# A change to a kernel

A Trainium2 kernel in raw Bass. Each change is traced through the code before it is run; then its result is given, and at the end why.

## The inputs

From the reference program:

~~~python
kernel_name = 'mk_xattn_seq_d4_seqx_r8_47b00c'
~~~

The reference program's inputs, by name, type and shape:

~~~text
x: float32 [16, 56, 256]
ctx_1024: float32 [16, 1500, 128]
pos_1xS: int32 [1, 56]
mask_BxS2_bk0: bool [16, 1500]
mask_BxS_ik0: int32 [16, 56]
L0_xattn_W_mem: float32 [256, 128]
L0_xattn_W_gate: float32 [256, 512]
L0_xattn_b_gate: float32 [256]
L0_xattn_norm_w: float32 [256]
L1_xattn_ln_q_g: float32 [256]
L1_xattn_ln_q_b: float32 [256]
L1_xattn_Wq: float32 [256, 1024]
L1_xattn_Wkv: float32 [128, 2048]
L1_xattn_Wo: float32 [1024, 256]
L1_xattn_attn_gate: float32 [1]
L1_xattn_ln_ff_g: float32 [256]
L1_xattn_ln_ff_b: float32 [256]
L1_xattn_W1: float32 [256, 1024]
L1_xattn_W2: float32 [1024, 256]
L1_xattn_ff_gate: float32 [1]
L2_xattn_ln_in_w: float32 [256]
L2_xattn_ln_post_attn_w: float32 [256]
L2_xattn_ln_post_cross_w: float32 [256]
L2_xattn_v_qkv: float32 [256, 768]
L2_xattn_l_qkv: float32 [256, 768]
L2_xattn_v_dense: float32 [256, 256]
L2_xattn_l_dense: float32 [256, 256]
L2_xattn_cq_w: float32 [256, 128]
L2_xattn_ckv_w: float32 [128, 256]
L2_xattn_cdense_w: float32 [128, 256]
L2_xattn_v_gate: float32 [256, 688]
L2_xattn_v_up: float32 [256, 688]
L2_xattn_v_down: float32 [688, 256]
L2_xattn_l_gate: float32 [256, 688]
L2_xattn_l_up: float32 [256, 688]
L2_xattn_l_down: float32 [688, 256]
L3_xattn_ln_q_g: float32 [256]
L3_xattn_ln_q_b: float32 [256]
L3_xattn_Wq: float32 [256, 1024]
L3_xattn_Wkv: float32 [128, 2048]
L3_xattn_Wo: float32 [1024, 256]
L3_xattn_attn_gate: float32 [1]
L3_xattn_ln_ff_g: float32 [256]
L3_xattn_ln_ff_b: float32 [256]
L3_xattn_W1: float32 [256, 1024]
L3_xattn_W2: float32 [1024, 256]
L3_xattn_ff_gate: float32 [1]
~~~

## The kernel

This version passes the check below. Parts that the changes do not touch are left out, as marked.

~~~python
import numpy as np
import concourse.bass as bass
from concourse import mybir
from concourse.alu_op_type import AluOpType as ALU
from contextlib import ExitStack
F32 = mybir.dt.float32
F32R = mybir.dt.float32r
BF16 = mybir.dt.bfloat16
U8 = mybir.dt.uint8
I32 = mybir.dt.int32
ACT = mybir.ActivationFunctionType
AX = mybir.AxisListType
B, S, D, C, KEYS = 16, 56, 256, 128, 1500
PAD = 64
NT = B * PAD // 128
HEADS = 16
HQ = HEADS * S
RT = HQ // 128
KP, KT = 125, 12
CH = 3
CHK = KEYS // CH
DH = 64
INNER = HEADS * DH
FF = 4 * D
HD2, CHD = 16, 8
II = 688
IT = [(i, min(128, II - i)) for i in range(0, II, 128)]
VECTORS = [f"L{l}_{n}" for l in (1, 3) for n in ("ln_q_g", "ln_q_b", "ln_ff_g", "ln_ff_b")] + [
    "L2_ln_in_w", "L2_ln_post_attn_w", "L2_ln_post_cross_w"]
BIG = 3.3895313892515355e38
HALF = B // 2
class Tally:
    def __init__(self, handle):
        self.handle, self.count = handle, 0
class Point:
    def __init__(self, tally, value, loop=None):
        self.tally, self.value, self.loop = tally, value, loop
class Loop:
    def __init__(self, trips, tallies):
        self.trips, self.at_start, self.per = trips, {s: s.count for s in tallies}, {}
    def close(self):
        for s, c in self.at_start.items():
            self.per[s] = s.count - c
            s.count += (self.trips - 1) * self.per[s]
class Queue:
    def __init__(self, tally, step):
        self.step = step
        self.items, self.stack, self.tally, self.held, self.loop = [], [], tally, [], None
        self.last = None
    def do(self, fn, *waits, tally=None, by=1, quiet=False, apart=False):
        waits = self.held + list(waits)
        self.held = []
        s = None if quiet else (tally or self.tally)
        if s:
            s.count += by
        self.items.append((fn, [w for w in waits if w], s, by, apart))
        p = Point(s, s.count, self.loop) if s else None
        if p:
            self.last = p
        return p
    def wait(self, *points):
        self.held += list(points)
def emit(eng, items, step):
    def write(items, it, loop):
        waited = {}
        for item in items:
            if isinstance(item[0], Loop):
# ... lines 68 to 70 left out
                continue
            fn, waits, s, by, apart = item
            need, on_register = {}, False
            for w in waits:
# ... lines 75 to 82 left out
            for (sig, per), value in need.items():
                if waited.get((sig, per), -1) >= value:
                    continue
                waited[(sig, per)] = value
                eng.wait_ge(sig.handle, it * per + value if per else value)
                on_register = on_register or (per and loop is not None)
            if on_register and apart:
# ... lines 90 to 96 left out
class Program:
    def __init__(self, nc, ctx):
        self.nc, self.ctx, self.tallies = nc, ctx, []
        self.pe, self.act, self.dve, self.pool, self.sp = (
            Queue(self.tally(n), self.tally(n + "_step")) for n in ("s_pe", "s_act", "s_dve", "s_pool", "s_sp"))
        self.queues = [self.pe, self.act, self.dve, self.pool, self.sp]
        self.psum = [ctx.enter_context(nc.psum_tensor(f"bank{i}", [128, 512], F32)) for i in range(8)]
        self.bank_free = [None] * 8
        self.next_bank = 0
    def tally(self, name):
        s = Tally(self.ctx.enter_context(self.nc.semaphore(name)))
        self.tallies.append(s)
        return s
    def sbuf(self, name, width, dt=F32, scope=None):
        return (scope or self.ctx).enter_context(self.nc.sbuf_tensor(name, [128, width], dt))[:, :]
    def join(self, *more):
        last = [q.last for q in self.queues[:4]]
        for q in self.queues[:4]:
            q.wait(*last, *more)
        return last
    def bank(self):
        i = self.next_bank
        self.next_bank = (i + 1) % 8
        return i, self.psum[i], self.bank_free[i]
    def open_loop(self, trips):
        loop = Loop(trips, self.tallies)
        for q in self.queues:
            q.stack.append(q.items)
            q.items, q.loop = [], loop
        return loop
    def close_loop(self, loop):
        loop.close()
        for q in self.queues:
            body, q.items = q.items, q.stack.pop()
            q.items.append((loop, body))
            q.loop = None
def view(ap, dims, **sizes):
    return ap.rearrange(dims, **sizes)
def build(nc, io, out):
    ctx = ExitStack()
    with ctx:
        p = Program(nc, ctx)
        pe, act, dve, pool, sp = p.queues
        X = p.sbuf("x_nat", NT * D).rearrange("p (t d) -> p t d", t=NT)
        QO_flat = p.sbuf("q_and_o", B * HQ)
        QO = QO_flat.rearrange("p (b r) -> p b r", b=B)
        kt_raw = p.sbuf("ctx_T", KEYS)
        kn_raw = p.sbuf("ctx_nat", KT * C)
        mask_raw = p.sbuf("mask_bytes", KEYS, U8)
        value_w = p.sbuf("value_weights", INNER)
        ident = p.sbuf("ident", 128)
        vecs = p.sbuf("vectors", 2 * len(VECTORS))
        gates = p.sbuf("gates", 4)
        mv = p.sbuf("stats", NT * 6).rearrange("p (t s) -> p t s", t=NT)
        mean_var = p.sbuf("mean_var", NT * 2).rearrange("p (t s) -> p t s", t=NT)
        st = p.sbuf("row_stats", 8 * NT).rearrange("p (a t) -> p a t", t=NT)
        expert = p.sbuf("expert", 2 * NT).rearrange("p (a t) -> p a t", t=NT)
        rope = p.sbuf("rope", 2 * HD2)
        causal = p.sbuf("causal", S)
        head8 = p.sbuf("head8", HEADS)
        head16 = p.sbuf("head16", 8)
        mx = p.sbuf("row_max", 2 * 8).rearrange("p (a c) -> p a c", a=2)
        self_st = p.sbuf("self_stats", 3 * 16).rearrange("p (k c) -> p k c", k=3)
        dense = ExitStack()
        XT = p.sbuf("x_T", 4 * B * PAD, scope=dense).rearrange("p (k n) -> p k n", k=4)
        A = p.sbuf("area", 12 * B * PAD, scope=dense)
        W = p.sbuf("weights", 10240, scope=dense)
        small = p.sbuf("small", 640, scope=dense)
        dense.close()
        l0_p_T = [A[:, i * 3072:(i + 1) * 3072].rearrange("p (k c) -> p k c", k=KT) for i in range(2)]
        l0_scores = [A[:, 6144 + i * KEYS:6144 + (i + 1) * KEYS] for i in range(2)]
        l0_zeros = A[:, 9144:9144 + KEYS]
        att = ExitStack()
        def parts(name, width):
            return [[p.sbuf(f"{name}_{part}{i}", width, F32R, scope=att) for i in range(2)]
                    for part in ("high", "low")]
        KTs, KNs, QSs = parts("keys_T", KEYS), parts("keys_nat", KT * C), parts("q_stage", 256)
        PTs = [[x.rearrange("p (k c) -> p k c", k=KT) for x in both] for both in parts("p_T", KT * 256)]
        SB = [p.sbuf(f"scores{i}", KEYS, scope=att) for i in range(2)]
        MB = [p.sbuf(f"mask{i}", KEYS, BF16, scope=att) for i in range(2)]
        att.close()
        s_const = p.tally("s_const")
        s_w = {n: p.tally(f"s_w_{n}") for n in ("l0", "l0b", "l1a", "l1b", "l2a", "l2b", "l3a", "l3b")}
        s_out = p.tally("s_out")
        def load(dst, src, sig, *waits):
            return sp.do(lambda e, it: e.dma_start(dst, src), *waits, tally=sig, by=16)
        def vec(name, k):
            c = 2 * VECTORS.index(name) + k
            return vecs[:, c:c + 1]
        L0W = W[:, 8192:10240]
        w_mem = L0W[:, 0:2 * C].rearrange("p (k c) -> p k c", k=2)
        w_memT = L0W[:, 256:512]
        w_gateT = L0W[:, 512:1536].rearrange("p (k n) -> p k n", k=4)
        b_gate = L0W[:, 1536:1792]
        norm_w = L0W[:, 1792:2048]
        x0T = XT[:, 0:2, :].rearrange("p k (b q) -> p k b q", b=B)
        load(w_mem, io["W_mem"].rearrange("(k p) c -> p k c", p=128), s_w["l0"])
        load(XT[:, 0:2, :], io["xT"], s_w["l0"])
        load(ident, io["ident"], s_w["l0"])
        def gated_names(l):
            return {n: f"L{l}_{n}" for n in ("ln_q_g", "ln_q_b", "ln_ff_g", "ln_ff_b")}
        ctx_rows = io["ctx"].rearrange("b (p k) c -> b p (k c)", p=KP)
        def memory_attention(tag, per_trip, units, groups, q_src, dest, kt_buf, kn_buf, copy_q, peel):
            nb, U, G = per_trip, len(units), len(groups)
            sp.wait(*[q.last for q in p.queues[:4]])
            trips = B // nb
            kt_sig = [p.tally(f"s_{tag}_kt{i}") for i in range(nb)]
            kn_sig = [p.tally(f"s_{tag}_kn{i}") for i in range(nb)]
            s_q = p.tally(f"s_{tag}_q")
            s_sc = p.tally(f"s_{tag}_scores")
            s_mx = p.tally(f"s_{tag}_max")
            s_ex = p.tally(f"s_{tag}_exp")
            s_nm = p.tally(f"s_{tag}_norm")
            s_rc = p.tally(f"s_{tag}_recip")
            s_nx = p.tally(f"s_{tag}_negmax")
            s_tr = p.tally(f"s_{tag}_transposed")
            s_ea = p.tally(f"s_{tag}_evac_act")
            s_ed = p.tally(f"s_{tag}_evac_dve")
            s_pv = p.tally(f"s_{tag}_sums")
            s_ov = p.tally(f"s_{tag}_o_out")
            group_of, col_of = {}, {}
            for g, (us, _, _) in enumerate(groups):
                for n, u in enumerate(us):
                    group_of[u], col_of[u] = g, 128 * n
            last_unit = {b: max(u for u in range(U) for x in units[u] if x[2] == b) for b in range(nb)}
            first_unit = {b: min(u for u in range(U) for x in units[u] if x[2] == b) for b in range(nb)}
            last_group = {b: max(g for g in range(G) for x in groups[g][2] if x[0] == b)
                          for b in range(nb)}
            rows_free = {b: groups[last_group[b]][1][-1] - U for b in range(nb)}
            def trip(depth, drain, carried, loop, index):
                now, missed, first = {}, set(), depth == 0
                def at(name, i):
                    if (name, i) in now:
                        return now[(name, i)]
                    if (name, i) in carried:
                        c = carried[(name, i)]
                        return Point(c.tally, c.value, loop) if loop else c
                    missed.add((name, i))
                    return None
                def loads(b):
                    def batch(it):
                        return index(it) * nb + b
                    scores_done = at("scores", last_unit[b] - U)
                    now[("kt", b)] = sp.do(
                        lambda e, it: e.dma_start(
                            kt_buf(b), io["ctxT"][bass.ds(batch(it), 1)].rearrange("o c k -> (o c) k")),
                        scores_done, tally=kt_sig[b], by=16, apart=True)
                def load_rows(b):
                    def batch(it):
                        return index(it) * nb + b
                    sums_done = at("sums", last_group[b] - G)
                    for lo, hi in ((0, 112), (112, KP)):
                        now[("kn", b)] = sp.do(
                            lambda e, it, lo=lo, hi=hi: e.dma_start(
                                kn_buf(b)[lo:hi, :],
                                ctx_rows[bass.ds(batch(it), 1), lo:hi, :]
                                .rearrange("o p n -> (o p) n")),
                            sums_done, tally=kn_sig[b], by=16, apart=True)
                def stage(b):
                    now[("q", b)] = pool.do(
                        lambda e, it: copy_q(e, b, index(it)),
                        at("scores", last_unit[b] - U), tally=s_q)
                def scores(u):
                    for c in range(CH):
                        for n, (row, m, b, q0) in enumerate(units[u]):
                            now[("scores", u)] = now[("scores%d" % c, u)] = pe.do(
                                lambda e, it, c=c, row=row, m=m, b=b, q0=q0: e.matmul(
                                    p.psum[c][row:row + m, 0:CHK], q_src(b)[:, q0:q0 + m],
                                    kt_buf(b)[:, c * CHK:(c + 1) * CHK], start=True, stop=True),
                                at("kt", b), at("q", b), at("max%d" % c, u - 1),
                                tally=s_sc)
                def maxima(u):
                    for c in range(CH):
                        now[("max", u)] = now[("max%d" % c, u)] = dve.do(
                            lambda e, it, c=c: e.tensor_tensor_reduce(
                                out=l0_scores[u % 2][:, c * CHK:(c + 1) * CHK], in0=p.psum[c][:, 0:CHK],
                                in1=l0_zeros[:, c * CHK:(c + 1) * CHK], scale=1.0, scalar=-BIG,
                                op0=ALU.add, op1=ALU.max, accum_out=mx[:, u % 2, c:c + 1]),
                            at("scores%d" % c, u),
                            at("transposed", u - 2), at("exp", u - 2), tally=s_mx, apart=True)
                    now[("negmax", u)] = dve.do(
                        lambda e, it: e.tensor_reduce(mx[:, u % 2, 3:4], mx[:, u % 2, 0:3], AX.X,
                                                      ALU.max, negate=True),
                        now[("max", u)], tally=s_nx)
                def exponentials(u):
                    now[("exp", u)] = act.do(
                        lambda e, it: e.activation(l0_scores[u % 2], l0_scores[u % 2], ACT.Exp,
                                                   bias=mx[:, u % 2, 3:4],
                                                   accum_out=mx[:, u % 2, 4:5]),
                        at("negmax", u), tally=s_ex)
                def normalise(u):
                    now[("recip", u)] = dve.do(
                        lambda e, it: e.reciprocal(mx[:, u % 2, 5:6], mx[:, u % 2, 4:5]),
                        at("exp", u), tally=s_rc)
                    now[("norm", u)] = dve.do(
                        lambda e, it: e.tensor_scalar(l0_scores[u % 2], l0_scores[u % 2], mx[:, u % 2, 5:6], None,
                                                      ALU.mult),
                        now[("recip", u)], tally=s_nm)
                def transposes(u):
                    for c in range(CH):
                        for k in range(4):
                            x = pe.do(
                                lambda e, it, c=c, k=k: e.transpose(
                                    p.psum[3 + c][0:KP, 128 * k:128 * k + 128],
                                    l0_scores[u % 2][:, (4 * c + k) * KP:(4 * c + k + 1) * KP], ident),
                                at("norm", u), at("evac%d" % c, u - 1),
                                tally=s_tr, quiet=(k < 3))
                        now[("transposed", u)] = now[("transposed%d" % c, u)] = x
                def evacuate(u, c):
                    g = group_of[u % U]
                    gi = g if u >= 0 else g - G
                    dst = l0_p_T[g % 2][0:KP, 4 * c:4 * c + 4, col_of[u % U]:col_of[u % U] + 128]
                    src = p.psum[3 + c][0:KP, :].rearrange("p (k r) -> p k r", k=4)
                    if c < 2:
                        fn, q, s = (lambda e, it: e.copy(dst, src)), act, s_ea
                    else:
                        fn, q, s = (lambda e, it: e.tensor_copy(dst, src)), dve, s_ed
                    now[("evac%d" % c, u)] = q.do(fn, at("transposed%d" % c, u), at("sums", gi - 2),
                                                  tally=s)
                def sums(g, part, parts):
                    us, _, work = groups[g % G]
                    todo = [(k, w) for w in work for k in range(KT)]
                    n = len(todo)
                    for i in range(n * part // parts, n * (part + 1) // parts):
                        k, (b, c0, width, o0) = todo[i]
                        bi, ui = b + (g // G) * nb, us[-1] + (g // G) * U
                        x = pe.do(
                            lambda e, it, k=k, b=b, c0=c0, width=width, o0=o0: e.matmul(
                                p.psum[6 + g % 2][:, o0:o0 + width], kn_buf(b)[0:KP, k * C:(k + 1) * C],
                                l0_p_T[g % 2][0:KP, k, c0:c0 + width], start=(k == 0), stop=(k == KT - 1)),
                            at("kn", bi), at("evac0", ui), at("evac1", ui), at("evac2", ui),
                            at("o_out", g - 2), tally=s_pv, quiet=(i < n - 1))
                    if part == parts - 1:
                        now[("sums", g)] = x
                def o_out(g):
                    work = groups[g % G][2]
                    width = max(o0 + w for _, _, w, o0 in work)
                    back = -(g // G)
                    now[("o_out", g)] = dve.do(
                        lambda e, it: e.tensor_copy(dest(g % G, index(it) - back),
                                                    p.psum[6 + g % 2][:, 0:width]),
                        at("sums", g), tally=s_ov)
                def in_slot(s):
                    for g, (_, slots, _) in enumerate(groups):
                        for n, x in enumerate(slots):
                            for back in range(min(depth, 2) + 1):
                                if x == s + back * U:
                                    yield g - back * G, n, len(slots)
                def out_in_slot(s):
                    for g, (_, slots, _) in enumerate(groups):
                        for back in range(min(depth, 2) + 1):
                            if slots[-1] + 1 == s + back * U:
                                yield g - back * G
                slots_here = max(x[1][-1] for x in groups) + 2 - U if drain else U
                if not drain:
                    for b in range(nb):
                        loads(b)
                        if first or rows_free[b] < 0:
                            load_rows(b)
                for s in range(slots_here):
                    if not drain:
                        for b in range(nb):
                            if first_unit[b] == s:
                                stage(b)
                        scores(s)
                        maxima(s)
                        exponentials(s)
                    for g, part, parts in in_slot(s):
                        if g < 0 or not drain:
                            sums(g, part, parts)
                    for b in range(nb):
                        if not (first or drain) and rows_free[b] == s:
                            load_rows(b)
                    for g in out_in_slot(s):
                        if g < 0 or not drain:
                            o_out(g)
                    if not drain:
                        normalise(s)
                    if (s == 0 and not first) or (s > 0 and not drain):
                        transposes(s - 1)
                        for c in range(CH):
                            evacuate(s - 1, c)
                return now, missed
            def shifted(now):
                size = {"q": nb, "kt": nb, "kn": nb, "sums": G, "o_out": G}
                return {(n, i - size.get(n, U)): v for (n, i), v in now.items()}
            carried = {}
            for j in range(peel):
                before = carried
                now, _ = trip(j, False, carried, None, lambda it, j=j: j)
                carried = {**{(n, i - {"q": nb, "kt": nb, "kn": nb, "sums": G,
                                       "o_out": G}.get(n, U)): v for (n, i), v in before.items()},
                           **shifted(now)}
            loop = p.open_loop(trips - peel)
            now, missed = trip(peel, False, carried, loop, lambda it: it + peel)
            p.close_loop(loop)
            after = shifted(now)
            for key, point in after.items():
                assert key not in missed, key
                if key in carried:
                    assert point.value == carried[key].value + loop.per[point.tally], key
            trip(trips, True, after, None, lambda it: trips)
            p.join()
        raw_free = {"kt": None, "kn": None, "mask": None}
        GROUPS = [[2 * g + n for n in range(2) if 2 * g + n < RT] for g in range((RT + 1) // 2)]
        NG = len(GROUPS)
        def cross_attention(tag, masked):
            nb, U, G, trips = 2, 2 * RT, 2 * NG, B // 2
            s_ktl, s_knl, s_ml = (p.tally(f"s_{tag}_{n}_loaded") for n in ("keysT", "keys", "mask"))
            s_kt, s_kn, s_mb, s_q = (p.tally(f"s_{tag}_{n}") for n in ("keysT", "keys", "mask", "q"))
            s_sc, s_mx, s_nx = (p.tally(f"s_{tag}_{n}") for n in ("scores", "max", "negmax"))
            s_ex, s_rc, s_nm = (p.tally(f"s_{tag}_{n}") for n in ("exp", "recip", "norm"))
            s_tr, s_eh, s_el = (p.tally(f"s_{tag}_{n}") for n in ("transposed", "high", "low"))
            s_pv, s_ov = (p.tally(f"s_{tag}_{n}") for n in ("sums", "o_out"))
            size = {"scores": U, "max": U, "negmax": U, "exp": U, "recip": U, "norm": U,
                    "transposed": U, "high": U, "low": U, "sums": G, "o_out": G, "q": G}
            slots_of = [[3 + u for u in us] for us in GROUPS]
            kn_slots = range(3, 3 + CH)
            def shifted(now):
                return {(n, i - size.get(n.rstrip("012"), nb)): v for (n, i), v in now.items()}
            def trip(carried, loop, index, kind):
                now, missed = {}, set()
                def at(name, i):
                    if (name, i) in now:
                        return now[(name, i)]
                    if (name, i) in carried:
                        c = carried[(name, i)]
                        return Point(c.tally, c.value, loop) if loop else c
                    missed.add((name, i))
                    return None
                def batch(it, v):
                    return bass.ds(index(it) * nb + v, 1)
                def load_kt(v):
                    now[("kt_raw", v)] = sp.do(
                        lambda e, it: e.dma_start(
                            kt_raw, io["ctxT"][batch(it, v)].rearrange("o c k -> (o c) k")),
                        at("kt2", v - 1), raw_free["kt"] if kind == "start" else None,
                        tally=s_ktl, by=16, apart=True)
                def load_kn(v):
                    for lo, hi in ((0, 112), (112, KP)):
                        now[("kn_raw", v)] = sp.do(
                            lambda e, it, lo=lo, hi=hi: e.dma_start(
                                kn_raw[lo:hi, :],
                                ctx_rows[batch(it, v), lo:hi, :].rearrange("o p n -> (o p) n")),
                            at("kn2", v - 1), raw_free["kn"] if kind == "start" else None,
                            tally=s_knl, by=16, apart=True)
                def load_mask(v):
                    if masked:
                        now[("mask_raw", v)] = sp.do(
                            lambda e, it: e.dma_start(
                                mask_raw, io["mask"][batch(it, v), :].to_broadcast([128, KEYS])),
                            at("mask", v - 1), raw_free["mask"] if kind == "start" else None,
                            tally=s_ml, by=16, apart=True)
                def cut(high, low, src, sig, *waits, moving=False):
                    if moving:
                        h = pool.do(lambda e, it: e.tensor_copy(high, src(it)), *waits, tally=sig)
                    else:
                        h = pool.do(lambda e, it: e.tensor_scalar(high, src(it), 1.0, 1.0,
                                                                  ALU.mult, ALU.mult),
                                    *waits, tally=sig, apart=True)
                    return pool.do(lambda e, it: e.tensor_tensor(
                        low, src(it), high.bitcast(F32), ALU.subtract), h, tally=sig, apart=True)
                def cut_kt(v, c):
                    cols = slice(c * CHK, (c + 1) * CHK)
                    now[("kt%d" % c, v)] = cut(
                        KTs[0][v % 2][:, cols], KTs[1][v % 2][:, cols], lambda it: kt_raw[:, cols], s_kt,
                        at("kt_raw", v), at("scores", (v - 1) * RT - 1))
                def cut_kn(v, c):
                    cols = slice(4 * c * C, 4 * (c + 1) * C)
                    now[("kn%d" % c, v)] = cut(
                        KNs[0][v % 2][0:KP, cols], KNs[1][v % 2][0:KP, cols],
                        lambda it: kn_raw[0:KP, cols], s_kn,
                        at("kn_raw", v), at("sums", (v - 1) * NG - 1))
                def cut_q(g):
                    v, us = g // NG, GROUPS[g % NG]
                    lo, n = 128 * us[0], 128 * len(us)
                    now[("q", g)] = cut(
                        QSs[0][g % 2][:, 0:n], QSs[1][g % 2][:, 0:n],
                        lambda it: QO[:, batch(it, v), lo:lo + n].rearrange("p o r -> p (o r)"), s_q,
                        at("scores", (g - 2) // NG * RT + GROUPS[(g - 2) % NG][-1]), moving=True)
                def bias(v):
                    if masked:
                        now[("mask", v)] = pool.do(
                            lambda e, it: e.tensor_scalar(MB[v % 2], mask_raw, -1.0, BIG,
                                                          ALU.add, ALU.mult),
                            at("mask_raw", v), at("max", (v - 1) * RT - 1), tally=s_mb, apart=True)
                def scores(u):
                    g, b = u // RT * NG + (u % RT) // 2, u // RT
                    lo = 128 * ((u % RT) % 2)
                    for c in range(CH):
                        cols = slice(c * CHK, (c + 1) * CHK)
                        for n, (i, j) in enumerate(((0, 0), (0, 1), (1, 0))):
                            x = pe.do(lambda e, it, c=c, i=i, j=j, n=n, cols=cols: e.matmul(
                                p.psum[c][:, 0:CHK], QSs[i][g % 2][:, lo:lo + 128], KTs[j][b][:, cols],
                                start=(n == 0), stop=(n == 2)),
                                at("kt%d" % c, b), at("q", g), at("max%d" % c, u - 1),
                                tally=s_sc, quiet=(n < 2))
                        now[("scores", u)] = now[("scores%d" % c, u)] = x
                def maxima(u):
                    b = u // RT
                    mb = MB[b] if masked else MB[0]
                    for c in range(CH):
                        now[("max", u)] = now[("max%d" % c, u)] = dve.do(
                            lambda e, it, c=c: e.tensor_tensor_reduce(
                                out=SB[u % 2][:, c * CHK:(c + 1) * CHK], in0=p.psum[c][:, 0:CHK],
                                in1=mb[:, c * CHK:(c + 1) * CHK], scale=1.0, scalar=-BIG,
                                op0=ALU.add, op1=ALU.max, accum_out=mx[:, u % 2, c:c + 1]),
                            at("scores%d" % c, u), at("mask", b if masked else 0),
                            at("transposed", u - 2), at("exp", u - 2), tally=s_mx, apart=True)
                    now[("negmax", u)] = dve.do(
                        lambda e, it: e.tensor_reduce(mx[:, u % 2, 3:4], mx[:, u % 2, 0:3], AX.X,
                                                      ALU.max, negate=True),
                        now[("max", u)], tally=s_nx)
                def exponentials(u):
                    now[("exp", u)] = act.do(
                        lambda e, it: e.activation(SB[u % 2], SB[u % 2], ACT.Exp,
                                                   bias=mx[:, u % 2, 3:4],
                                                   accum_out=mx[:, u % 2, 4:5]),
                        at("negmax", u), tally=s_ex)
                def normalise(u):
                    now[("recip", u)] = dve.do(
                        lambda e, it: e.reciprocal(mx[:, u % 2, 5:6], mx[:, u % 2, 4:5]),
                        at("exp", u), at("norm", u - 2), tally=s_rc)
                    now[("norm", u)] = act.do(
                        lambda e, it: e.activation(SB[u % 2], SB[u % 2], ACT.Copy,
                                                   scale=mx[:, u % 2, 5:6]),
                        now[("recip", u)], tally=s_nm)
                def transposes(u):
                    for c in range(CH):
                        for k in range(4):
                            x = pe.do(
                                lambda e, it, c=c, k=k: e.transpose(
                                    p.psum[3 + c][0:KP, 128 * k:128 * k + 128],
                                    SB[u % 2][:, (4 * c + k) * KP:(4 * c + k + 1) * KP], ident),
                                at("norm", u), at("low%d" % c, u - 1),
                                tally=s_tr, quiet=(k < 3))
                        now[("transposed", u)] = now[("transposed%d" % c, u)] = x
                def evacuate(u, c):
                    g = u // RT * NG + (u % RT) // 2
                    lo = 128 * ((u % RT) % 2)
                    high, low = (PTs[i][g % 2][0:KP, 4 * c:4 * c + 4, lo:lo + 128] for i in range(2))
                    src = p.psum[3 + c][0:KP, :].rearrange("p (k r) -> p k r", k=4)
                    h = act.do(lambda e, it: e.copy(high, src),
                               at("transposed%d" % c, u), at("sums", g - 2), tally=s_eh)
                    now[("low%d" % c, u)] = now[("low", u)] = dve.do(
                        lambda e, it: e.tensor_tensor(low, src, high.bitcast(F32), ALU.subtract),
                        h, tally=s_el)
                def sums(g, part, of):
                    us = GROUPS[g % NG]
                    b, width = g // NG, 128 * len(us)
                    last_u = b * RT + us[-1]
                    for k in range(KT * part // of, KT * (part + 1) // of):
                        cols = slice(k * C, (k + 1) * C)
                        for n, (i, j) in enumerate(((0, 0), (0, 1), (1, 0))):
                            stop = k == KT - 1 and n == 2
                            x = pe.do(
                                lambda e, it, k=k, i=i, j=j, n=n, cols=cols, stop=stop: e.matmul(
                                    p.psum[6 + g % 2][:, 0:width], KNs[i][b % 2][0:KP, cols],
                                    PTs[j][g % 2][0:KP, k, 0:width], start=(k == 0 and n == 0),
                                    stop=stop),
                                at("kn%d" % (k // 4), b), at("low", last_u), at("o_out", g - 2),
                                tally=s_pv, quiet=not stop)
                    if part == of - 1:
                        now[("sums", g)] = x
                def o_out(g):
                    us = GROUPS[g % NG]
                    lo, n = 128 * us[0], 128 * len(us)
                    now[("o_out", g)] = dve.do(
                        lambda e, it: e.tensor_copy(
                            QO[:, batch(it, g // NG), lo:lo + n].rearrange("p o r -> p (o r)"),
                            p.psum[6 + g % 2][:, 0:n]),
                        at("sums", g), tally=s_ov)
                if kind == "start":
                    load_kt(0), load_kn(0), load_mask(0)
                    if not masked:
                        now[("mask", 0)] = now[("mask", -nb)] = pool.do(
                            lambda e, it: e.memset(MB[0], 0.0), tally=s_mb)
                    cut_kt(0, 0), cut_q(0), bias(0), cut_kt(0, 1), cut_kt(0, 2)
                    load_kt(1), load_mask(1)
                    for c in range(CH):
                        cut_kn(0, c)
                    load_kn(1)
                    return now, missed
                first, last, drain = kind == "first", kind == "last", kind == "drain"
                work = {}
                for g in range(0 if first else -NG, 0 if drain else G):
                    ss = [g // NG * RT + x for x in slots_of[g % NG]]
                    for n, x in enumerate(ss):
                        if 0 <= x < (3 if drain else U):
                            work.setdefault(x, []).append((g, n, len(ss)))
                for s in range(3 if drain else U):
                    b, j = s // RT, s % RT
                    ahead = not drain and not (last and b == nb - 1)
                    ahead2 = not drain and not last
                    if not drain:
                        scores(s)
                        maxima(s)
                        exponentials(s)
                    for g, n, of in work.get(s, []):
                        sums(g, n, of)
                        if n == of - 1:
                            o_out(g)
                    if not drain:
                        if j % 2 == 0 and (ahead or j // 2 < NG - 1):
                            cut_q(b * NG + j // 2 + 1)
                        if j < CH and ahead:
                            cut_kt(b + 1, j)
                        if j in kn_slots and ahead:
                            cut_kn(b + 1, j - 3)
                        if j == RT - 1 and ahead:
                            bias(b + 1)
                        if ahead2 and j == CH - 1:
                            load_kt(b + 2)
                        if ahead2 and j == kn_slots[-1]:
                            load_kn(b + 2)
                        if ahead2 and j == RT - 1:
                            load_mask(b + 2)
                        normalise(s)
                    if (s > 0 and not drain) or (s == 0 and not first):
                        transposes(s - 1)
                        for c in range(CH):
                            evacuate(s - 1, c)
                return now, missed
            def whole(index, kind, carried):
                now, _ = trip(carried, None, index, kind)
                return {**shifted(carried), **shifted(now)}
            carried, _ = trip({}, None, lambda it: 0, "start")
            carried = whole(lambda it: 0, "first", carried)
            loop = p.open_loop(trips - 2)
            now, missed = trip(carried, loop, lambda it: it + 1, "more")
            p.close_loop(loop)
            after = shifted(now)
            for key, point in after.items():
                assert key not in missed, key
                if key in carried:
                    assert point.value == carried[key].value + loop.per[point.tally], key
            if not masked:
                after[("mask", 0)] = carried[("mask", -nb)]
            after = whole(lambda it: trips - 1, "last", after)
            raw_free["kt"], raw_free["kn"] = after[("kt2", -1)], after[("kn2", -1)]
            if masked:
                raw_free["mask"] = after[("mask", -1)]
            trip(after, None, lambda it: trips, "drain")
            p.join()
        turn = [0]
        def either(*engines):
            turn[0] += 1
            return (act, dve)[turn[0] % 2]
        def scale_out(dst, src, scale, *waits, q=None):
            q = q or either()
            if q is act:
                return act.do(lambda e, it: e.activation(dst, src, ACT.Copy, scale=scale), *waits)
            return dve.do(lambda e, it: e.tensor_scalar(dst, src, scale, None, ALU.mult), *waits)
        def product(steps, width, *waits, rows=128, row0=0, shape=None):
            i, bank, free = p.bank()
            for n, (lhsT, rhs) in enumerate(steps):
                o = bank[row0:row0 + rows, 0:width]
                x = pe.do(lambda e, it, lhsT=lhsT, rhs=rhs, o=o, n=n: e.matmul(
                    o, lhsT, rhs, start=(n == 0), stop=(n == len(steps) - 1)),
                    free, *waits, quiet=(n < len(steps) - 1))
            return i, bank, x
        def tokens(arr, k, half):
            return arr[:, k, :].rearrange("p (b q) -> p b q", b=B)[:, HALF * half:HALF * half + HALF, 0:S]
        def real(ap):
            return ap.rearrange("p (b q) -> p b q", q=S)
        def rstd(src, eps, scale, *waits):
            a = dve.do(lambda e, it: e.tensor_scalar(st[:, 0, :], src, scale, eps, ALU.mult, ALU.add),
                       *waits)
            r = act.do(lambda e, it: e.activation(st[:, 1, :], st[:, 0, :], ACT.Sqrt), a)
            return dve.do(lambda e, it: e.reciprocal(st[:, 2, :], st[:, 1, :]), r)
        XN = A[:, 8192:12288].rearrange("p (k t d) -> p k t d", k=2, t=NT)
        def transposed_norm(kind, g, bias, masked, *waits):
            if kind == "layer":
# ... lines 670 to 673 left out
                r = rstd(mean_var[:, :, 1], 1e-5, 1.0, done)
            else:
                for t in range(NT):
                    done = dve.do(lambda e, it, t=t: e.tensor_tensor_reduce(
                        out=XN[:, 1, t, :], in0=X[:, t, :], in1=X[:, t, :], scale=1.0, scalar=0.0,
                        op0=ALU.mult, op1=ALU.add, accum_out=st[:, 3, t:t + 1]), *waits)
                r = rstd(st[:, 3, :], 1e-6, 1.0 / D, done)
            if masked:
                for m in range(2):
                    r2 = dve.do(lambda e, it, m=m: e.tensor_tensor(
                        st[:, 4 + m, :], st[:, 2, :], expert[:, m, :], ALU.mult), r)
            n_k = 4 if masked else 2
            for m in range(2 if masked else 1):
                for t in range(NT):
                    if kind == "layer":
# ... lines 689 to 721 left out
        def pads(arr, k):
            return pool.do(lambda e, it: e.memset(
                arr.rearrange("p (x q) -> p x q", q=PAD)[:, 0:k * B, S:PAD], 0.0))
# ... lines 725 to 738 left out
        QS = W[:, 4096:4096 + 4 * PAD]
        def stage_q0(e, b, j):
            return e.tensor_copy(QS[:, b * PAD:(b + 1) * PAD],
                                 q0T[:, bass.ds(j * 4 + b, 1), :].rearrange("p o q -> p (o q)"))
        def dest0(g, j):
            return mcT.rearrange("p (t r) -> p t r", t=NT)[:, bass.ds(j * 2 + g, 1), :] \
                .rearrange("p o r -> p (o r)")
# ... lines 746 to 757 left out
        def w3(lo, k, n):
            return W[:, lo:lo + k * n].rearrange("p (k n) -> p k n", k=k)
        g_wq, g_wkT = w3(0, 2, INNER), w3(2048, 8, C)
        g_wo, g_w1, g_w2 = w3(4096, 8, D), w3(6144, 2, FF), w3(8192, 8, D)
        def load_gated_a(l, *waits):
            load(g_wq, io[f"L{l}_Wq"].rearrange("(k p) n -> p k n", p=128), s_w[f"l{l}a"], *waits)
            load(g_wkT, io[f"L{l}_WkT"].rearrange("(k p) n -> p k n", p=128), s_w[f"l{l}a"])
            load(value_w, io[f"L{l}_Wkv"][:, INNER:2 * INNER], s_w[f"l{l}a"])
        def load_gated_b(l, *waits):
            b = s_w[f"l{l}b"]
            load(g_wo, io[f"L{l}_Wo"].rearrange("(k p) n -> p k n", p=128), b, *waits)
            load(g_w1, io[f"L{l}_W1"].rearrange("(k p) n -> p k n", p=128), b)
            load(g_w2, io[f"L{l}_W2"].rearrange("(k p) n -> p k n", p=128), b)
# ... lines 771 to 806 left out
        def residual(t, bank, x, gate):
            if gate is None:
                return dve.do(lambda e, it: e.tensor_tensor(X[:, t, :], bank[:, 0:D], X[:, t, :],
                                                            ALU.add), x)
            return dve.do(lambda e, it: e.scalar_tensor_tensor(
                X[:, t, :], bank[:, 0:D], gates[:, gate:gate + 1], X[:, t, :], ALU.mult, ALU.add), x)
        def head_queries(q_dst, half, h):
            return QO[:, HALF * half:HALF * half + HALF, S * h:S * h + S]
# ... lines 815 to 908 left out
        i, bank, x = product([(onehot[0:S, :], table[0:S, :])], 2 * HD2, b2)
# ... lines 910 to 913 left out
        QKT = QO_flat[:, 0:4096].rearrange("p (k n) -> p k n", k=4)
        V = QO_flat[:, 4096:6144].rearrange("p (t d) -> p t d", t=NT)
        QB = QO_flat[:, 6144:8192].rearrange("p (b k h q) -> p b k h q", b=2, k=2, h=8)
        SS = QO_flat[:, 8192:9216].rearrange("p (j b q) -> p j b q", j=8, b=2)
        ST = QO_flat[:, 9216:10240].rearrange("p (j r) -> p j r", j=8)
        VS = QO_flat[:, 10240:10496]
# ... lines 920 to 925 left out
        before = [pe.last, dve.last, pool.last]
# ... lines 927 to 958 left out
        CN = A[:, 4096:6144].rearrange("p (t d) -> p t d", t=NT)
# ... lines 960 to 1031 left out
        WM = A[:, 1024:3072].rearrange("p (h c) -> p h c", h=HEADS)
# ... lines 1033 to 1057 left out
        CV = A[:, 0:HEADS * C].rearrange("p (h c) -> p h c", h=HEADS)
# ... lines 1059 to 1075 left out
        HT = A.rearrange("p (x n) -> p x n", x=12)
# ... lines 1077 to 1100 left out
        sp.do(None, done, quiet=True)
# ... lines 1102 to 1104 left out
                def run(eng, q=q):
                    emit(eng, q.items, q.step)
                {"sync": block.sync, "gpsimd": block.gpsimd, "scalar": block.scalar,
                 "tensor": block.tensor, "vector": block.vector}[name](run)
def natural(a):
    z = np.zeros((B, PAD) + a.shape[2:], a.dtype)
    z[:, :S] = a
    return np.ascontiguousarray(z.reshape(NT, 128, *a.shape[2:]).swapaxes(0, 1))
def kernel(**inputs):
# ... lines 1114 to 1158 left out
    io = {n: nc.dram_tensor(f"in_{n}", v.shape, mybir.dt.from_np(v.dtype), kind="ExternalInput").ap()
          for n, v in a.items()}
    out = nc.dram_tensor("out", (2, S, NT, D), F32, kind="ExternalOutput").ap()
# ... lines 1162 to 1166 left out
~~~

## The check

Each version is built for the chip and then run in the instruction-level simulator with its race detector on. The run must end, and the outputs must be finite and agree with the reference within bounds. A version can fail by a data race, a semaphore race, a deadlock, NaN or inf, wrong values, a read of memory that it has not written, or a refusal by the build. The simulator fills memory that was never written with NaN and refuses most reads of bytes that still belong to an earlier tile. The race detector takes semaphore waits and drains, with what follows from them, as order. Queue order serves between TensorE's matmuls and transposes, except in the row-tile case below; on another engine it does not order a compute instruction's write after an earlier compute instruction's read, whatever the distance. It also counts as data races, when nothing orders them, two engines on one PSUM bank and 32-partition quadrant, reads included; two matmuls from different row tiles of one tiling mode into one bank and quadrant; and two Pool instructions in which different Q7 cores both read or both write the same 16 partitions, the cores being counted from each operand's start partition. A wait on an engine's compute instruction covers its earlier compute instructions. Most reads of SBUF or PSUM bytes last written under another tensor's name are refused, padding included.

## Change 1, to the kernel above

~~~diff
--- before.py
+++ after.py
@@ -174,6 +174,9 @@
         PTs = [[x.rearrange("p (k c) -> p k c", k=KT) for x in both] for both in parts("p_T", KT * 256)]
         SB = [p.sbuf(f"scores{i}", KEYS, scope=att) for i in range(2)]
         MB = [p.sbuf(f"mask{i}", KEYS, BF16, scope=att) for i in range(2)]
+        diagonal = [p.sbuf(f"diagonal{i}", 128, scope=att) for i in range(2)]
+        inverse = [p.sbuf(f"inverse{i}", 256, scope=att) for i in range(2)]
+        ones = p.sbuf("ones", 128, scope=att)
         att.close()
         s_const = p.tally("s_const")
         s_w = {n: p.tally(f"s_w_{n}") for n in ("l0", "l0b", "l1a", "l1b", "l2a", "l2b", "l3a", "l3b")}
@@ -405,13 +408,16 @@
             s_ktl, s_knl, s_ml = (p.tally(f"s_{tag}_{n}_loaded") for n in ("keysT", "keys", "mask"))
             s_kt, s_kn, s_mb, s_q = (p.tally(f"s_{tag}_{n}") for n in ("keysT", "keys", "mask", "q"))
             s_sc, s_mx, s_nx = (p.tally(f"s_{tag}_{n}") for n in ("scores", "max", "negmax"))
-            s_ex, s_rc, s_nm = (p.tally(f"s_{tag}_{n}") for n in ("exp", "recip", "norm"))
+            s_ex, s_rc, s_dg = (p.tally(f"s_{tag}_{n}") for n in ("exp", "recip", "diagonal"))
             s_tr, s_eh, s_el = (p.tally(f"s_{tag}_{n}") for n in ("transposed", "high", "low"))
             s_pv, s_ov = (p.tally(f"s_{tag}_{n}") for n in ("sums", "o_out"))
-            size = {"scores": U, "max": U, "negmax": U, "exp": U, "recip": U, "norm": U,
+            s_sp, s_in = (p.tally(f"s_{tag}_{n}") for n in ("spread", "inverse"))
+            size = {"scores": U, "max": U, "negmax": U, "exp": U, "recip": U, "diagonal": U, "spread": G, "inverse": G,
                     "transposed": U, "high": U, "low": U, "sums": G, "o_out": G, "q": G}
             slots_of = [[3 + u for u in us] for us in GROUPS]
             kn_slots = range(3, 3 + CH)
+            def group_of(u):
+                return u // RT * NG + (u % RT) // 2
             def shifted(now):
                 return {(n, i - size.get(n.rstrip("012"), nb)): v for (n, i), v in now.items()}
             def trip(carried, loop, index, kind):
@@ -481,7 +487,7 @@
                                                           ALU.add, ALU.mult),
                             at("mask_raw", v), at("max", (v - 1) * RT - 1), tally=s_mb, apart=True)
                 def scores(u):
-                    g, b = u // RT * NG + (u % RT) // 2, u // RT
+                    g, b = group_of(u), u // RT
                     lo = 128 * ((u % RT) % 2)
                     for c in range(CH):
                         cols = slice(c * CHK, (c + 1) * CHK)
@@ -513,14 +519,27 @@
                                                    bias=mx[:, u % 2, 3:4],
                                                    accum_out=mx[:, u % 2, 4:5]),
                         at("negmax", u), tally=s_ex)
-                def normalise(u):
+                def reciprocals(u):
                     now[("recip", u)] = dve.do(
                         lambda e, it: e.reciprocal(mx[:, u % 2, 5:6], mx[:, u % 2, 4:5]),
-                        at("exp", u), at("norm", u - 2), tally=s_rc)
-                    now[("norm", u)] = act.do(
-                        lambda e, it: e.activation(SB[u % 2], SB[u % 2], ACT.Copy,
+                        at("exp", u), at("diagonal", u - 2), tally=s_rc)
+                    now[("diagonal", u)] = act.do(
+                        lambda e, it: e.activation(diagonal[u % 2], ident, ACT.Copy,
                                                    scale=mx[:, u % 2, 5:6]),
-                        now[("recip", u)], tally=s_nm)
+                        now[("recip", u)], at("spread", group_of(u - 2)), tally=s_dg)
+                def spread(g):
+                    us, bank = GROUPS[g % NG], p.psum[6 + g % 2]
+                    n = 128 * len(us)
+                    for i, u in enumerate(us):
+                        u += g // NG * RT
+                        x = pe.do(
+                            lambda e, it, i=i, u=u: e.matmul(
+                                bank[:, 128 * i:128 * i + 128], ones, diagonal[u % 2],
+                                start=True, stop=True),
+                            at("diagonal", u), at("o_out", g - 2), tally=s_sp)
+                    now[("spread", g)] = x
+                    now[("inverse", g)] = act.do(
+                        lambda e, it: e.copy(inverse[g % 2][:, 0:n], bank[:, 0:n]), x, tally=s_in)
                 def transposes(u):
                     for c in range(CH):
                         for k in range(4):
@@ -528,11 +547,11 @@
                                 lambda e, it, c=c, k=k: e.transpose(
                                     p.psum[3 + c][0:KP, 128 * k:128 * k + 128],
                                     SB[u % 2][:, (4 * c + k) * KP:(4 * c + k + 1) * KP], ident),
-                                at("norm", u), at("low%d" % c, u - 1),
+                                at("exp", u), at("low%d" % c, u - 1),
                                 tally=s_tr, quiet=(k < 3))
                         now[("transposed", u)] = now[("transposed%d" % c, u)] = x
                 def evacuate(u, c):
-                    g = u // RT * NG + (u % RT) // 2
+                    g = group_of(u)
                     lo = 128 * ((u % RT) % 2)
                     high, low = (PTs[i][g % 2][0:KP, 4 * c:4 * c + 4, lo:lo + 128] for i in range(2))
                     src = p.psum[3 + c][0:KP, :].rearrange("p (k r) -> p k r", k=4)
@@ -554,7 +573,7 @@
                                     p.psum[6 + g % 2][:, 0:width], KNs[i][b % 2][0:KP, cols],
                                     PTs[j][g % 2][0:KP, k, 0:width], start=(k == 0 and n == 0),
                                     stop=stop),
-                                at("kn%d" % (k // 4), b), at("low", last_u), at("o_out", g - 2),
+                                at("kn%d" % (k // 4), b), at("low", last_u), at("inverse", g),
                                 tally=s_pv, quiet=not stop)
                     if part == of - 1:
                         now[("sums", g)] = x
@@ -562,12 +581,13 @@
                     us = GROUPS[g % NG]
                     lo, n = 128 * us[0], 128 * len(us)
                     now[("o_out", g)] = dve.do(
-                        lambda e, it: e.tensor_copy(
+                        lambda e, it: e.tensor_tensor(
                             QO[:, batch(it, g // NG), lo:lo + n].rearrange("p o r -> p (o r)"),
-                            p.psum[6 + g % 2][:, 0:n]),
-                        at("sums", g), tally=s_ov)
+                            p.psum[6 + g % 2][:, 0:n], inverse[g % 2][:, 0:n], ALU.mult),
+                        at("sums", g), at("inverse", g), tally=s_ov, apart=True)
                 if kind == "start":
                     load_kt(0), load_kn(0), load_mask(0)
+                    now[("ones", 0)] = pool.do(lambda e, it: e.memset(ones, 1.0), tally=s_q)
                     if not masked:
                         now[("mask", 0)] = now[("mask", -nb)] = pool.do(
                             lambda e, it: e.memset(MB[0], 0.0), tally=s_mb)
@@ -588,9 +608,19 @@
                     b, j = s // RT, s % RT
                     ahead = not drain and not (last and b == nb - 1)
                     ahead2 = not drain and not last
+                    before = s > 0 if first else s == 0 if drain else True
+                    if before:
+                        reciprocals(s - 1)
                     if not drain:
                         scores(s)
                         maxima(s)
+                    if before:
+                        transposes(s - 1)
+                        for c in range(CH):
+                            evacuate(s - 1, c)
+                    if before and ((s - 1) % RT % 2 == 1 or (s - 1) % RT == RT - 1):
+                        spread(group_of(s - 1))
+                    if not drain:
                         exponentials(s)
                     for g, n, of in work.get(s, []):
                         sums(g, n, of)
@@ -611,11 +641,6 @@
                             load_kn(b + 2)
                         if ahead2 and j == RT - 1:
                             load_mask(b + 2)
-                        normalise(s)
-                    if (s > 0 and not drain) or (s == 0 and not first):
-                        transposes(s - 1)
-                        for c in range(CH):
-                            evacuate(s - 1, c)
                 return now, missed
             def whole(index, kind, carried):
                 now, _ = trip(carried, None, index, kind)
~~~

### Trace

1. Hunks in order.
 - Five SBUF buffers join the `att` scope: `diagonal` 2×128, `inverse` 2×256 and `ones` 128 floats.
 - Tally `s_nm` gives way to `s_dg`; `s_sp` and `s_in` are new; `size` gains diagonal (U), spread (G) and inverse (G); `group_of` is a helper.
 - `normalise` splits: `reciprocals` writes `mx` column 5 and a scaled identity, `spread` multiplies `ones` by it into bank 6 + g%2, and ACT copies that to `inverse`.
 - `transposes` waits for exp instead of norm.
 - `sums` waits for `inverse` instead of `o_out(g-2)`.
 - `o_out` multiplies by `inverse`, with `apart=True`.
 - `ones` is memset on Pool under `s_q`.
 - The slot order moves reciprocals, transposes, evacuations and spread ahead of `exponentials(s)`.

2. Space, in floats.
 - `att` was 6000 + 6144 + 1024 + 12288 + 3000 + 1500 = 29956; with 896 more it is 30852. The `dense` scope is 27264, so `att` governs.
 - The permanent buffers are X 2048, QO 14336, kt_raw 1500, kn_raw 1536, mask 375, value_w 1024 and ident 128, with about 346 of small ones: 21293.
 - The total is 52145 floats, 208580 bytes. The Trainium skill's SBUF page gives about 208 KiB usable, leaving about 4,200 bytes. Padding some 40 buffers by up to 31 bytes each still fits. The new buffers lie past the end of `dense`, so dense tensors do not alias them.

3. Algebra and operand legality.
 - RT=7, NG=4, U=14, G=8, groups [0,1],[2,3],[4,5],[6].
 - The spread output is sum over k of ones[k,m]·diag[k,n], which is 1/sum of row n on every partition m.
 - `sums` yields [C, rows], so `inverse[:, 0:n]` scales the right columns, 128·i for the group's i-th unit.
 - Normalising after the product is equivalent, and unnormalised weights are at most 1.
 - The matmul is fp32 SBUF into fp32 PSUM, 128 columns. `o_out` has one PSUM and one SBUF input, both starting at partition 0. ACT Copy with a pointer scale was already in use. All are legal.

4. Does anything order `ones` before its first read? No line calls `at("ones")`. The memset is the first increment of `s_q`, before `cut_q(0)`, whose two instructions bring it to 3. `scores(0)` on PE waits `at("q", g)`, value 3. By the check's rule, a wait on an engine's compute instruction covers its earlier compute instructions. Spread(0) comes later on PE at slot 2, so the memset is ordered. A loop trip adds 16 to `s_q`, and the offset of 1 cancels in the carried assertion.

5. Which slots run spread? (s-1)%7 is odd or 6: s = 2, 4, 6, 7, 9, 11, 13, and 0 for the previous trip's last group. At s=0, `group_of(-1)` is -1, us=[6], u=6-7=-1, and buffer -1%2=1 matches the old unit 13. `reciprocals(-1)` has just put diagonal(-1) in `now`. In the first trip s=0 is skipped; the drain runs only s=0. Each group is spread once.

6. Is `diagonal[u%2]` overwritten early? Diagonal(u) is emitted at slot u+1 and waits `spread(group_of(u-2))`. For u=2 that is g0, emitted at slot 2; u=7 needs g2 (slot 6); u=8 needs g3 (slot 7); u=9 needs g4 (slot 9). In the next trip u=0 needs group -2, the old 6 from slot 13. Each exists before the wait. In the first trip u=0 and 1 get None, with no earlier reader since the join.

7. Banks 6 and 7.
 - Spread(g) waits o_out(g-2), the last DVE read of that bank; g2 at slot 6 waits g0's read from slot 4.
 - `start=True` for i=1 clears bits only, so the data of i=0 stays, and nothing accumulates on it.
 - ACT reads the bank after the last spread matmul. Sums(g) waits `inverse(g)`, so PE does not meet ACT there, and its first matmul overwrites with start.
 - The dropped `o_out(g-2)` wait follows through spread and inverse. The same chain orders the rewrite of `inverse[g%2]` after o_out(g-2) read it.

8. `SB` without the norm step: transposes read it after exp(u). Maxima(u+2) rewrites it after waiting transposed(u) and exp(u), the former emitted at slot u+1. The in-place scaling that needed more order is gone.

9. `mx` columns.
 - Column 4: exp(u+2) waits negmax(u+2), which follows recip(u) on DVE, and a wait on the later one covers the earlier.
 - Column 5: recip(u+2) waits diagonal(u), its reader.
 - Columns 0 to 2: max(u+2) waits exp(u), which waited negmax(u).
 - Column 3: negmax(u+2) follows that same exp(u) wait.

10. Can the new order lock? In slot s:
 - PE: scores(s), transposes(s-1), spread, sums.
 - ACT: diagonal(s-1), three high copies, inverse, exp(s).
 - DVE: recip(s-1), maxima(s), low(s-1), o_out.
 Scores(s) needs max(s-1) from the previous slot. Transposes need exp(s-1) and low(s-2), also previous. Diagonal needs recip, and spread needs diagonal. Exp(s) needs negmax(s), which needs scores(s), ahead of spread on PE. No edge points to a later instruction on a blocked queue.

11. Are the carried values consistent? The first trip gives 13 diagonals, 13 spread matmuls and 7 inverses. A loop trip gives 14, 14 and 8. Key (diagonal,-2) goes 13 to 27, (spread,-2) 13 to 27, and (inverse,-2) 7 to 15: carried plus `per` each time. Missed keys such as (spread,-1) are present before use because slot 0 makes them. The drain finds inverse(-2) from slot 13 and makes inverse(-1) itself; its sums for -2 run in slots 0 and 1, and for -1 in slot 2.

12. Unseen parts: the handling of `apart` in `emit` is partly left out, though `cut` uses the same flag for a `tensor_tensor`. A later rebinding of `ones`, `diagonal` or `inverse` in hidden lines cannot be excluded, as lambdas run at emit; no printed line rebinds them.

13. Weighing: no fault was found in order, counts, space or algebra. The riskiest new access is spread's write to a bank shared with sums and `o_out`, closed by `at("o_out", g - 2)` together with `at("inverse", g)` in sums; the unnamed `ones` read is closed by the `s_q` wait in scores. The forecast is a pass.

Verdict before the run: it passes the check (chance of passing: 88 in 100).

### Result

The version failed with a data race.

~~~text
RaceCondition: Single-core race (core 0)
WRITE(p_T_high0) without proper synchronization with prior op READ(p_T_high0) which is PE instruction #741, but this WRITE is only synchronized with PE instructions through #734.
Prior Instruction I-5288 :  PE Matmult out=[dt.float32@bank6_set:[[512, 128], [1, 256]]] in=[dt.float32r@p_T_high0_set+1536:[[3072, 125], [1, 256]], dt.float32r@keys_nat_low0_set+768:[[1536, 125], [1, 128]]] start_tensor_calc=False stop_tensor_calc=False tile_size=(128, 128) tile_position=(0, 0) 
Current Instruction I-2170 : ACT TensorCopy wait:S[s_l1_transposed]>=23 out=[dt.float32r@p_T_high0_set+1024:[[3072, 125], [256, 4], [1, 128]]] in=[dt.float32@bank4_set:[[512, 125], [1, 512]]]  update:S[s_l1_high]++1
~~~

## Trying a fix

ACT's write of `p_T_high0` at +1024 (k=4, first column half, `bank4`, transposed >= 23 = 7*3+2) is `evacuate(7, 1)`, group 4. PE #741 reads k=6 at width 256 with `keys_nat_low0`: group 2, opening its second half. That half runs in slot 8. The change moved `evacuate(s - 1, c)` above the `work` loop, so in slot 8 `at("sums", 2)` finds neither `now` nor `carried` and yields None: only the transposes, through #734, are awaited. Slot 1 likewise lacks `at("sums", -2)` for unit 0. The `low` write has only this same wait, through `h`. Sums must be recorded before the evacuations; moving the `work` loop up mends both slots and keeps transposes ahead of `exponentials(s)`, as the change intended.

~~~diff
--- before.py
+++ after.py
@@ -615,4 +615,8 @@
                         scores(s)
                         maxima(s)
+                    for g, n, of in work.get(s, []):
+                        sums(g, n, of)
+                        if n == of - 1:
+                            o_out(g)
                     if before:
                         transposes(s - 1)
@@ -623,8 +627,4 @@
                     if not drain:
                         exponentials(s)
-                    for g, n, of in work.get(s, []):
-                        sums(g, n, of)
-                        if n == of - 1:
-                            o_out(g)
                     if not drain:
                         if j % 2 == 0 and (ahead or j // 2 < NG - 1):
~~~

Slots 8 and 1 now record sums 2 and -2 before the evacuations look them up, so the copies wait for the last reader. Sums need `low` and `inverse` only from earlier slots: group 0 has both in slot 2 and starts in slot 3, group 3 has both in slot 7 and runs in slot 9. No queue cycle appears, and counts and space are unchanged. The remaining risk is a second fault hidden behind this one, in left-out lines or in `apart`. Chance of passing: 87 in 100.

The patched version passed the check.

The pass bears out that recording the sums before the evacuations closes the race; the patched version was not run on a chip. This cures the fault: slots 8 and 1 now get the missing wait. It gives up a part of the change's order, since transposes, and with them the evacuations, now come behind the sums in every slot that has sums. By the printed code, moving the evacuations alone below the `work` loop would also serve, though this was not run, at the price of queuing the high copies behind `exponentials(s)`.

## Why change 1 failed

The deciding rule is in `at(name, i)`: it returns a point only for an event already in `now` or `carried`, otherwise `None`, and `do` drops that wait. Before the change, `sums` preceded `evacuate` within the slot, so the wait existed. A chip could be harmed: ACT may overwrite weights PE has yet to read. The Trainium skill's overview calls unsynchronised access to the same memory a real hazard.

The trace in hindsight. No step visited `at("transposed%d" % c, u), at("sums", g - 2)` in `evacuate`. Steps 6 and 7 tested waits on spread and `o_out` by slot, but the moved evacuation's wait was never put through the same test. Step 10 asked only whether the moved order could lock; a wait that vanishes cannot lock. Step 11 took missed keys as harmless, giving (spread,-1) as its example, although in a loop trip that key is made in slot 0 and is not missed.

The assertion `key not in missed` cannot catch the fault, since `shifted` stores ("sums", 2) as ("sums", -6). Step 13's claim of no fault in order falls with this; the counts and space sums recheck, and the patched version passed with them unchanged.

To carry over. When a change moves a call within a software-pipelined slot and its waits are looked up by event name, recheck each lookup of the moved call and each lookup of an event that it records, unchanged ones included: a lookup made before its event is recorded, in this trip or a carried one, yields no wait.
